# Pacing of the indirect embedding gathers on the GpSimd queue

A Trainium2 kernel in raw Bass, reviewed for correctness before it was run.

## The reference

~~~python
import numpy as np
import jax
import jax.numpy as jnp
def _softmax(x, axis=-1):
    return jax.nn.softmax(x, axis=axis)
def _gelu(x):
    return jax.nn.gelu(x, approximate=True)
def _silu(x):
    return jax.nn.silu(x)
def _sigmoid(x):
    return jax.nn.sigmoid(x)
def _layernorm(x, axis=-1, eps=1e-05):
    m = jnp.mean(x, axis=axis, keepdims=True)
    v = jnp.var(x, axis=axis, keepdims=True)
    return (x - m) / jnp.sqrt(v + eps)
def _scatter_add(tgt, idx, src, axis=0):
    return tgt.at[idx].add(src)
def _segment_sum(src, seg, n):
    return jax.ops.segment_sum(src, seg, n)
kernel_name = 'mk_rec_standalone_d1_rec_r8_9939aa'
def setup_inputs(seed: int=0):
    np.random.seed(seed)
    _w = jnp.asarray
    def _rec_inputs():
        import jax
        import jax.numpy as jnp
        _rk = jax.random.key(seed)
        r_x_dense = -0.00338568 + 1.0005 * jax.random.normal(jax.random.fold_in(_rk, 1), (1024, 13), jnp.float32)
        r_x_sparse = jnp.stack([jax.random.randint(jax.random.fold_in(jax.random.fold_in(_rk, 2), 0), (1024,), 6, 49999, jnp.int32), jax.random.randint(jax.random.fold_in(jax.random.fold_in(_rk, 2), 1), (1024,), 4, 49989, jnp.int32), jax.random.randint(jax.random.fold_in(jax.random.fold_in(_rk, 2), 2), (1024,), 0, 49999, jnp.int32), jax.random.randint(jax.random.fold_in(jax.random.fold_in(_rk, 2), 3), (1024,), 0, 49991, jnp.int32), jax.random.randint(jax.random.fold_in(jax.random.fold_in(_rk, 2), 4), (1024,), 1, 49996, jnp.int32), jax.random.randint(jax.random.fold_in(jax.random.fold_in(_rk, 2), 5), (1024,), 1, 6250, jnp.int32), jax.random.randint(jax.random.fold_in(jax.random.fold_in(_rk, 2), 6), (1024,), 0, 49994, jnp.int32), jax.random.randint(jax.random.fold_in(jax.random.fold_in(_rk, 2), 7), (1024,), 6, 49999, jnp.int32), jax.random.randint(jax.random.fold_in(jax.random.fold_in(_rk, 2), 8), (1024,), 0, 6250, jnp.int32), jax.random.randint(jax.random.fold_in(jax.random.fold_in(_rk, 2), 9), (1024,), 5, 49999, jnp.int32), jax.random.randint(jax.random.fold_in(jax.random.fold_in(_rk, 2), 10), (1024,), 2, 49994, jnp.int32), jax.random.randint(jax.random.fold_in(jax.random.fold_in(_rk, 2), 11), (1024,), 5, 49997, jnp.int32), jax.random.randint(jax.random.fold_in(jax.random.fold_in(_rk, 2), 12), (1024,), 0, 49999, jnp.int32), jax.random.randint(jax.random.fold_in(jax.random.fold_in(_rk, 2), 13), (1024,), 1, 49998, jnp.int32), jax.random.randint(jax.random.fold_in(jax.random.fold_in(_rk, 2), 14), (1024,), 1, 49994, jnp.int32), jax.random.randint(jax.random.fold_in(jax.random.fold_in(_rk, 2), 15), (1024,), 2, 6250, jnp.int32), jax.random.randint(jax.random.fold_in(jax.random.fold_in(_rk, 2), 16), (1024,), 4, 49999, jnp.int32), jax.random.randint(jax.random.fold_in(jax.random.fold_in(_rk, 2), 17), (1024,), 0, 6250, jnp.int32), jax.random.randint(jax.random.fold_in(jax.random.fold_in(_rk, 2), 18), (1024,), 1, 49998, jnp.int32), jax.random.randint(jax.random.fold_in(jax.random.fold_in(_rk, 2), 19), (1024,), 1, 49998, jnp.int32), jax.random.randint(jax.random.fold_in(jax.random.fold_in(_rk, 2), 20), (1024,), 2, 49998, jnp.int32), jax.random.randint(jax.random.fold_in(jax.random.fold_in(_rk, 2), 21), (1024,), 2, 49995, jnp.int32), jax.random.randint(jax.random.fold_in(jax.random.fold_in(_rk, 2), 22), (1024,), 3, 49998, jnp.int32), jax.random.randint(jax.random.fold_in(jax.random.fold_in(_rk, 2), 23), (1024,), 2, 49997, jnp.int32), jax.random.randint(jax.random.fold_in(jax.random.fold_in(_rk, 2), 24), (1024,), 9, 6250, jnp.int32), jax.random.randint(jax.random.fold_in(jax.random.fold_in(_rk, 2), 25), (1024,), 2, 49993, jnp.int32)], axis=1)
        return (r_x_dense, r_x_sparse)
    r_x_dense, r_x_sparse = _rec_inputs()
    def _L0_rec_setup():
        import jax, jax.numpy as jnp
        import numpy as np
        N_DENSE = 13
        N_FIELDS = 26
        VOCAB = 6250
        K = 64
        BATCH = 2048
        HID = N_FIELDS * (N_FIELDS - 1) // 2 + N_FIELDS * K + N_DENSE
        key = jax.random.key(seed)
        ks = jax.random.split(key, 7)
        x_dense = jax.random.normal(ks[0], (BATCH, N_DENSE), dtype=jnp.float32)
        x_sparse = jax.random.randint(ks[1], (BATCH, N_FIELDS), 0, VOCAB)
        lim_e = np.sqrt(6.0 / (VOCAB + K))
        emb_tables = jax.random.uniform(ks[2], (N_FIELDS, VOCAB, K), minval=-lim_e, maxval=lim_e, dtype=jnp.float32)
        lim1 = np.sqrt(1.0 / HID)
        w1 = jax.random.uniform(ks[3], (HID, HID), minval=-lim1, maxval=lim1, dtype=jnp.float32)
        b1 = jax.random.uniform(ks[4], (HID,), minval=-lim1, maxval=lim1, dtype=jnp.float32)
        w2 = jax.random.uniform(ks[5], (HID, 1), minval=-lim1, maxval=lim1, dtype=jnp.float32)
        b2 = jax.random.uniform(ks[6], (1,), minval=-lim1, maxval=lim1, dtype=jnp.float32)
        return {'x_dense': x_dense, 'x_sparse': x_sparse, 'emb_tables': emb_tables, 'w1': w1, 'b1': b1, 'w2': w2, 'b2': b2}
    _L0_rec_all = _L0_rec_setup()
    _L0_rec_in = {k: v for k, v in _L0_rec_all.items() if k in ('emb_tables', 'w1', 'b1', 'w2', 'b2')}
    del _L0_rec_all
    return {'r_x_dense': r_x_dense, 'r_x_sparse': r_x_sparse, 'L0_rec_emb_tables': _L0_rec_in['emb_tables'], 'L0_rec_w1': _L0_rec_in['w1'], 'L0_rec_b1': _L0_rec_in['b1'], 'L0_rec_w2': _L0_rec_in['w2'], 'L0_rec_b2': _L0_rec_in['b2']}
def reference(r_x_dense, r_x_sparse, L0_rec_emb_tables, L0_rec_w1, L0_rec_b1, L0_rec_w2, L0_rec_b2):
    import jax
    import jax.numpy as jnp
    def _L0_rec_ref(x_dense, x_sparse, emb_tables, w1, b1, w2, b2):
        import jax, jax.numpy as jnp
        import numpy as np
        N_DENSE = 13
        N_FIELDS = 26
        VOCAB = 6250
        K = 64
        BATCH = 2048
        HID = N_FIELDS * (N_FIELDS - 1) // 2 + N_FIELDS * K + N_DENSE
        B = x_dense.shape[0]
        field_idx = jnp.arange(N_FIELDS)
        sparse_embed = emb_tables[field_idx[None, :], x_sparse]
        z = sparse_embed.reshape(B, N_FIELDS * K)
        gram = jnp.einsum('bik,bjk->bij', sparse_embed, sparse_embed)
        iu, ju = jnp.triu_indices(N_FIELDS, k=1)
        inner = gram[:, iu, ju]
        dnn_in = jnp.concatenate([x_dense, z, inner], axis=-1)
        h = jax.nn.relu(dnn_in @ w1 + b1)
        out = jax.nn.sigmoid(h @ w2 + b2)
        return out
    y = _L0_rec_ref(r_x_dense, r_x_sparse, L0_rec_emb_tables, L0_rec_w1, L0_rec_b1, L0_rec_w2, L0_rec_b2)
    return y
_drawn_inputs = setup_inputs
def setup_inputs(seed=0):
    import zlib
    import numpy as np
    out = dict(_drawn_inputs(seed))
    spreads = {}
    factors = {'r_x_dense': 5.385,
     'L0_rec_emb_tables': 8.0,
     'L0_rec_w1': 6.286,
     'L0_rec_b1': 8.0,
     'L0_rec_w2': 7.992}
    for name, (base, spread) in spreads.items():
        noise = np.random.default_rng([zlib.crc32(name.encode()), seed]).standard_normal(out[name].shape)
        drawn = base * np.exp(spread * noise) if base else spread * noise
        out[name] = jnp.asarray(drawn.astype(out[name].dtype))
    for name, factor in factors.items():
        out[name] = (out[name] * factor).astype(out[name].dtype)
    return out
~~~

## The kernel before

This version passed the check below.

~~~python
import concourse.bass as bass
from concourse import mybir
from contextlib import ExitStack
def product_interaction_mlp_kernel(nc, x_dense, x_sparse, emb, w1, b1, w2, b2, out):
    fp32 = mybir.dt.float32
    f32r = mybir.dt.float32r
    i32 = mybir.dt.int32
    ALU = mybir.AluOpType
    ACT = mybir.ActivationFunctionType
    AX = mybir.AxisListType
    P = 128
    BATCH, DENSE = x_dense.shape
    FIELDS, VOCAB, K = emb.shape
    HID = w1.shape[0]
    TILES = BATCH // P
    GROUP = 2
    PAIRS = FIELDS * (FIELDS - 1) // 2
    FP = FIELDS // 2
    TAIL = PAIRS + DENSE + 1
    TT = -(-TAIL // P)
    KT = FP + TT
    FIRST_PAIRS = (TT - 1) * P - DENSE - 1
    FULL = (TT - 1) * P
    HEAD = 64
    REST = PAIRS - FIRST_PAIRS - HEAD
    LOW_X = HEAD + REST
    LOW_W = slice(96, 96 + REST)
    SECOND = HEAD + 3 * REST
    PAIR_ROWS = HID - PAIRS
    HALVES = 2
    CW = [502, 500]
    HW = sum(CW)
    HSTEP = HID - HW
    CHUNKS = 4
    COL = [h * HSTEP + o for h in range(HALVES) for o in (0, CW[0])]
    WIDTH = CW * HALVES
    WIDE = 3
    EARLY_PAIRS = 2
    JOINT = [[((0,), 0, 1), ((1,), 0, 1)] + [((0, 1), k, 1) for k in range(1, FP)],
             [((2, 3), k, min(2, FP - k)) for k in range(0, FP, 2)]]
    RUNS = [[(1, [0], [0]), (0, [0], [0]), (1, [0], [1]), (0, [0], [1])]]
    RUNS += [[(1, [k], [0, 1]), (0, [k], [0, 1])] for k in (1, 2, 3)]
    RUNS += [[(0, [k], [0, 1]), (1, [k], [0, 1]), (1, [k + 1], [0, 1]), (0, [k + 1], [0, 1])] for k in (4, 6, 8)]
    RUNS += [[(0, [10], [0, 1]), (1, [10], [0, 1]), (1, [11, 12], [0, 1]), (0, [11, 12], [0, 1])]]
    CLOSE = 2
    BATCHES = [(0, 3), (3, 4), (7, 4), (11, FP - 11)]
    PARTS_OF = [(0, 7), (7, FP - 7)]
    QUAD = 32
    SIDES = 4
    APART = P // SIDES
    GB = 8
    GBANKS = APART // GB
    WARM_UP = 36
    XS = 4
    LEAD = 4
    AHEAD = 2.5
    SPREAD = 0.6
    TAIL_AFTER = {(1, 0, 9): [(0, 1)], (1, 0, 10): [(0, 0)], (2, 0, 4): [(1, 0)]}
    TURN, PIECES_OF, BATCH_OF = [], [], {}
    def add_turn(pair, h, ks, kind, tiles=None, pieces_of=None):
        TURN.append((ks, [3, 2] if h and pair == 0 else [2 * h, 2 * h + 1],
                     [GROUP * pair + b for b in (range(GROUP) if tiles is None else tiles)], kind))
        PIECES_OF.append(len(TURN) - 1 if pieces_of is None else pieces_of)
    for q, turns in enumerate(RUNS):
        for h, ks, tiles in turns:
            BATCH_OF[len(TURN)] = q
            add_turn(0, h, ks, "Z", tiles, len(TURN) - 2 if q == 0 and tiles == [1] else None)
    for pair in range(1, TILES // GROUP):
        for h in range(HALVES):
            split = pair == 1 and h == 0
            last = FP if split else KT
            for ks in [[k] for k in range(last - CLOSE)] + [list(range(last - CLOSE, last))]:
                add_turn(pair, h, ks, "Z" if split else "F")
                for tail_of in TAIL_AFTER.get((pair, h, ks[-1]), []):
                    add_turn(tail_of[0], tail_of[1], list(range(FP, KT)), "E")
    TURNS = len(TURN)
    PIECE = [(u, k) for u in range(TURNS) if PIECES_OF[u] == u for k in TURN[u][0]]
    PIECES = len(PIECE)
    FIRST_PIECE = [PIECE.index((PIECES_OF[u], TURN[u][0][0])) for u in range(TURNS)]
    FREE_AFTER = [max(v for v in range(TURNS) if PIECES_OF[v] == u) + 1 for u, _ in PIECE]
    LOADS = [(m, i) for m in range(PIECES) for i in range(2 if PIECE[m][1] == KT - 1 else 1)]
    FIRST_LOAD = [LOADS.index((m, 0)) for m in range(PIECES)] + [len(LOADS)]
    def sum_in(u, t, c):
        kind = TURN[u][3]
        if kind == "Z" and c == WIDE:
            return ("C", t, BATCH_OF[u])
        return (kind, t, c)
    def sums_of(u):
        _, cs, tiles, kind = TURN[u]
        return [sum_in(u, t, c) for c in cs for t in tiles]
    LAST_OF, FIRST_OF = {}, {}
    for u in range(TURNS):
        for s in sums_of(u):
            LAST_OF[s] = u
            FIRST_OF.setdefault(s, u)
    CLOSED = [s for u in range(TURNS) for s in sums_of(u) if LAST_OF[s] == u]
    SUMS = [s for s in CLOSED if s[0] in "EF"]
    ZSUMS = [s for s in CLOSED if s[0] == "Z" or s[0] == "C" and s[2] == 0]
    ADDED = [s for s in CLOSED if s[0] == "E" or s[0] == "C" and s[2] > 0]
    SIGNALLED = [s for s in CLOSED if s != sums_of(LAST_OF[s])[-1]]
    def kept(t, c):
        return GROUP * c + t % GROUP
    PLAN = {
        ('J', 0): [-0.8, 1.0, 2.1, 5.1, 6.1, 8.9, 10.6, 13.1, 14.6, 17.1, 18.6, 20.1, 20.9, 22.4],
        ('J', 1): [25.3, 25.8, 28.6, 29.9, 33.1, 35.0, 37.4],
        ('O', 0): [15.5, 23.8],
        ('G', 0): [24.7, 24.9, 25.5, 26.2],
        ('R', 0): [28.3],
        ('X', 0): [33.4],
        ('O', 1): [28.1, 29.8],
        ('G', 1): [31.6, 31.7, 31.7, 32.5],
        ('R', 1): [33.4],
        ('X', 1): [35.2],
        ('O', 2): [35.8, 38.3],
        ('G', 2): [40.4, 41.0, 41.2, 42.5],
        ('R', 2): [44.8],
        ('X', 2): [50.7],
        ('O', 3): [44.7, 45.2],
        ('G', 3): [48.2, 48.3, 49.5, 49.6],
        ('R', 3): [50.3],
        ('X', 3): [52.2],
        ('T', 4): [51.2, 51.6, 52.8, 54.2],
        ('O', 4): [53.8, 54.8],
        ('G', 4): [56.1, 56.3, 56.8, 56.9],
        ('R', 4): [58.3],
        ('X', 4): [66.5],
        ('T', 5): [53.5, 54.0, 54.1, 56.0],
        ('O', 5): [60.1, 60.5],
        ('G', 5): [63.9, 64.4, 64.5, 65.5],
        ('R', 5): [65.9],
        ('X', 5): [67.2],
        ('T', 6): [77.4, 77.9, 81.6, 82.0],
        ('O', 6): [86.3, 87.2],
        ('G', 6): [88.7, 88.7, 88.8, 89.1],
        ('R', 6): [90.5],
        ('X', 6): [93.5],
        ('T', 7): [73.6, 73.8, 77.5, 80.1],
        ('O', 7): [91.0, 92.4],
        ('G', 7): [94.7, 95.4, 95.7, 95.7],
        ('R', 7): [96.4],
        ('X', 7): [97.5],
    }
    WARM = []
    KINDS = "JTOGRXW"
    plan = [(int(10 * u + 0.5), KINDS.index(kind), t, q, kind)
            for (kind, t), places in PLAN.items() for q, u in enumerate(places)]
    plan += [(int(10 * u + 0.5), KINDS.index("W"), i, n, "W") for i, (u, n) in enumerate(WARM)]
    EARLY, LATE, WITHIN = {}, {}, {}
    for u, _, t, q, kind in sorted(plan):
        (EARLY if u % 10 < 5 else LATE).setdefault(u // 10, []).append((kind, t, q))
        if u % 10 >= 8:
            WITHIN.setdefault(u // 10 + 1, []).append((kind, t, q))
    FIRST = -1
    ORDER = [e for u in range(FIRST, TURNS) for e in EARLY.get(u, []) + LATE.get(u, [])]
    UNIT = {e: u for u in range(FIRST, TURNS) for e in EARLY.get(u, []) + LATE.get(u, [])}
    def count(kinds, event):
        return sum(e[0] in kinds for e in ORDER[:ORDER.index(event) + 1])
    def between(u):
        return [e for e in EARLY.get(u, []) + LATE.get(u, []) if e not in WITHIN.get(u + 1, [])]
    BANKS = 8
    SEATS = [[] for _ in range(BANKS)]
    SEAT = {}
    def sit(who, b):
        for n in (b, b + 1) if who[0] == "G" else (b,):
            SEATS[n].append(who)
        SEAT[who] = b
    wide_turns = len(BATCH_OF)
    seen = {}
    for u in range(FIRST, TURNS):
        sides = [6, 7] if u < wide_turns else [4, 5, 6, 7]
        here = [s for s in sums_of(u) if FIRST_OF[s] == u] if u >= 0 else []
        for who in here + WITHIN.get(u, []) + between(u):
            kind, t, c = who
            if kind in "OR":
                continue
            if kind == "Z":
                b = GROUP * c + t % GROUP
            elif kind == "F":
                b = GROUP * (c % 2) + t % GROUP
            elif kind == "G":
                b = min(sides[::2], key=lambda n: max(seen.get(n, n - BANKS), seen.get(n + 1, n + 1 - BANKS)))
                seen[b + 1] = len(SEAT) + 1
            else:
                b = min(sides, key=lambda n: seen.get(n, n - BANKS))
            sit(who, b)
            seen[b] = len(SEAT)
    def seated_before(who):
        out = []
        for seats in SEATS:
            n = seats.index(who) if who in seats else 0
            if n and seats[n - 1] not in out:
                out.append(seats[n - 1])
        return out
    def slices_of(event):
        kind, t, q = event
        if kind == "J":
            tiles, first, n = JOINT[t][q]
            return [(b, k) for b in tiles for k in range(first, first + n)]
        first, n = BATCHES[q]
        return [(t, k) for k in range(first, first + n)]
    def slices_event(t, k):
        if t < GROUP * EARLY_PAIRS:
            return next(("J", t // GROUP, q) for q, (tiles, first, n) in enumerate(JOINT[t // GROUP])
                        if t in tiles and first <= k < first + n)
        return next(("T", t, q) for q, (first, n) in enumerate(BATCHES) if first <= k < first + n)
    GATHERS = [(b, f) for pair in range(EARLY_PAIRS) for tiles, first, n in JOINT[pair]
               for k in range(first, first + n) for b in tiles for f in (2 * k, 2 * k + 1)]
    GATHERS += [(t, f) for t in range(GROUP * EARLY_PAIRS, TILES) for f in range(FIELDS)]
    GATE, due = {}, TURNS
    for t, f in reversed(GATHERS):
        due = min(due - SPREAD, UNIT[slices_event(t, f // 2)] - AHEAD)
        GATE[(t, f)] = int(due)
    def placed(q, s):
        quad = (APART * s + GB * q) // QUAD
        m0 = GB * q % QUAD
        return slice(QUAD * quad, QUAD * (quad + 1)), slice(m0, m0 + GB)
    SPL = 6
    RAW = 4
    def turns_before(m):
        return FREE_AFTER[m - SPL] if m >= SPL else 0
    def by_act(t):
        return (0, 1, 2) if t < 4 else (0, 2)
    def act_banks(t, q):
        return sum(len(by_act(b)) for b in range(t)) + sum(g <= q for g in by_act(t))
    def dve_banks(t, q):
        return GBANKS * t + q + 1 - act_banks(t, q)
    ACT_COPIES = (0, 1, 2, 3)
    two = "p a s f b -> p f (a s) b"
    sorted_rows = "p (a s b) -> p s a b"
    emb_rows = emb.rearrange("f v k -> (f v) k")
    def row_of(i):
        return sum(FIELDS - 1 - m for m in range(i))
    with ExitStack() as ctx:
        def sb(name, shape, dt):
            return ctx.enter_context(nc.sbuf_tensor(name, shape, dt))
        def sem(name):
            return ctx.enter_context(nc.semaphore(name))
        idx = sb("idx", [P, TILES, FIELDS], i32)
        ident = sb("ident", [P, P], fp32)
        dense = sb("dense", [P, TILES, DENSE], fp32)
        w2b = sb("w2b", [P, HALVES, HW], fp32)
        b2b = sb("b2b", [TILES, 1], fp32)
        z = sb("z", [P, 2, FIELDS * K], fp32)
        x_hi = sb("x_hi", [P, XS, KT, P], f32r)
        x_lo = sb("x_lo", [P, XS, KT, P], f32r)
        pair_u = sb("pair_u", [P, APART // 2, SIDES, QUAD, 2], f32r)
        pair_v = sb("pair_v", [P, APART // 2, SIDES, QUAD, 2], f32r)
        gram = sb("gram", [P, QUAD, FIELDS], fp32)
        square = sb("square", [P, FIELDS, QUAD], fp32)
        wrap = gram[:].bitcast(i32).rearrange("p (t m) f -> p t (m f)", t=QUAD)[:, 0:TILES, :]
        base = square[:].bitcast(i32).rearrange("p f m -> p (f m)").rearrange("p (t f) -> p t f", f=FIELDS)[:, 0:TILES, :]
        tail = sb("tail", [P, (TT + 1) * P], fp32)
        tail_head = tail[:, FULL:FULL + 3 * HEAD].rearrange("p (c h) -> p c h", c=3)
        tail_rest = tail[:, FULL + 3 * HEAD:FULL + 3 * HEAD + 3 * REST].rearrange("p (c r) -> p c r", c=3)
        w_raw = sb("w_raw", [P, RAW, HW], fp32)
        w_hi = sb("w_hi", [P, SPL, HW], f32r)
        w_lo = sb("w_lo", [P, SPL, HW], f32r)
        zpart = sb("zpart", [P, GROUP * CHUNKS, CW[0]], fp32)
        weighed = sb("weighed", [P, CW[0]], mybir.dt.bfloat16)
        parts = sb("parts", [P, TILES * CHUNKS], fp32)
        logits = sb("logits", [P, TILES], fp32)
        y = sb("y", [TILES, P], fp32)
        early = sb("early", [P, 1], fp32)
        ps = ctx.enter_context(nc.psum_tensor("ps", [P, BANKS, 512], fp32))
        idx_in = sem("idx_in")
        idx_rest = sem("idx_rest")
        dense_in = sem("dense_in")
        w2_in = sem("w2_in")
        b2_in = sem("b2_in")
        w_in = [sem(f"w_in{j}") for j in range(RAW)]
        base_done = sem("base_done")
        ident_zero = sem("ident_zero")
        ident_done = sem("ident_done")
        idx_step = sem("idx_step")
        idx_done = sem("idx_done")
        w2_zero = sem("w2_zero")
        gathered_j = [[sem(f"gathered_j{p}_{q}") for q in range(len(JOINT[p]))] for p in range(EARLY_PAIRS)]
        gathered = [[sem(f"gathered{z}_{q}") for q in range(len(BATCHES))] for z in range(2)]
        transposed = sem("transposed")
        x_hi_done = sem("x_hi_done")
        x_lo_done = sem("x_lo_done")
        pairs_act = sem("pairs_act")
        pairs_dve = sem("pairs_dve")
        gram_made = sem("gram_made")
        gram_act = sem("gram_act")
        gram_dve = sem("gram_dve")
        pad_zero = sem("pad_zero")
        turned = sem("turned")
        tail_done = sem("tail_done")
        w_hi_done = sem("w_hi_done")
        w_lo_done = sem("w_lo_done")
        w_used = sem("w_used")
        sum_made = sem("sum_made")
        zpart_done = sem("zpart_done")
        added = sem("added")
        weighed_done = sem("weighed_done")
        sum_done = sem("sum_done")
        y_made = sem("y_made")
        y_done = sem("y_done")
        out_done = sem("out_done")
        block = ctx.enter_context(nc.Block())
        def ahead(u):
            return [m for m in range(2, PIECES) if max(PIECE[m][0] - LEAD, turns_before(m) - 1, 0) == u]
        def bank(event):
            return ps[:, SEAT[event], :]
        def transfers(n):
            m, i = LOADS[n]
            return {FP: 4, KT - 1: 7 if i else 2}.get(PIECE[m][1], 1)
        def wanted(t, q, s):
            b = SEAT[("G", t, q)]
            of = ps[QUAD * s:QUAD * (s + 1), b:b + 2, :].rearrange("p n (m c) -> p (n m) c", c=P)
            of = of[:, :, QUAD * s:QUAD * (s + 1)].rearrange("p m (r k) -> p m r k", r=2)
            rows, at = placed(q, s)
            return gram[rows, at, :].rearrange("p m (k r) -> p m r k", r=2), of[:, :, :, 0:FP]
        def raw_count(m):
            return 16 * sum(transfers(i) for i in range(m % RAW, m + 1, RAW))
        def raw(n):
            return w_raw[0:SECOND if LOADS[n][1] else P, n % RAW, :]
        def high_of(n):
            m, i = LOADS[n]
            return w_lo[0:SECOND, m % SPL, :] if i else w_hi[:, m % SPL, :]
        def sum_ended(engine, s):
            if s in SIGNALLED:
                engine.wait_ge(sum_made, SIGNALLED.index(s) + 1)
            else:
                engine.wait_ge(w_used, LAST_OF[s] + 1)
        @block.sync
        def _(sp):
            by_tile = x_sparse.rearrange("(t p) f -> p t f", p=P)
            sp.dma_start(idx[:, 0:GROUP, :], by_tile[:, 0:GROUP, :]).then_inc(idx_in, 16)
            def load(n):
                (m, i), slot = LOADS[n], n % RAW
                u, k = PIECE[m]
                lo = min(COL[c] for c in TURN[u][1])
                cols = slice(lo, lo + HW)
                if n >= RAW:
                    sp.wait_ge(w_lo_done, n - RAW + 1)
                def put(at, first, count):
                    sp.dma_start(w_raw[at:at + count, slot, :], w1[first:first + count, cols]).then_inc(w_in[slot], 16)
                if k < FP:
                    put(0, DENSE + P * k, P)
                elif k == FP:
                    put(0, 0, DENSE)
                    sp.dma_start(w_raw[DENSE:DENSE + 1, slot, :], b1[cols].unsqueeze(0)).then_inc(w_in[slot], 16)
                    n = P - DENSE - 1
                    put(DENSE + 1, PAIR_ROWS, n // 16 * 16)
                    put(DENSE + 1 + n // 16 * 16, PAIR_ROWS + n // 16 * 16, n % 16)
                elif k < KT - 1:
                    put(0, PAIR_ROWS + P * (k - FP) - DENSE - 1, P)
                else:
                    put(0, PAIR_ROWS + FIRST_PAIRS, HEAD)
                    if i == 0:
                        put(HEAD, PAIR_ROWS + FIRST_PAIRS, HEAD)
                    else:
                        for c in range(3):
                            at = HEAD + REST * c
                            put(at, HID - REST, 16)
                            put(at + 16, HID - REST + 16, REST - 16)
            load(0)
            sp.dma_start(idx[:, GROUP:TILES, :], by_tile[:, GROUP:TILES, :]).then_inc(idx_rest, 16)
            for n in range(1, 6):
                load(n)
            for n in range(6, len(LOADS)):
                if n == 26:
                    sp.wait_ge(w2_zero, 1)
                    for h in range(HALVES):
                        o = 2 if h else 0
                        sp.dma_start(w2b[:, h, o:HW],
                                     w2[h * HSTEP + o:h * HSTEP + HW, :].rearrange("n o -> o n")
                                     .broadcast_to([P, HW - o])).then_inc(w2_in, 16)
                    sp.dma_start(b2b[:], b2.unsqueeze(0).broadcast_to([TILES, 1])).then_inc(b2_in, 16)
                if n == 14:
                    for b in range(2):
                        for s in range(SIDES):
                            sp.dma_start(dense[APART * s + b:APART * (s + 1):2, :, :],
                                         x_dense.rearrange("(t a s b) d -> s b a t d", a=APART // 2, s=SIDES, b=2)[s, b]
                                         ).then_inc(dense_in, 16)
                load(n)
            sp.wait_ge(y_done, 1)
            sp.dma_start(out.rearrange("(t p) o -> t (p o)", p=P), y[:]).then_inc(out_done, 16)
            sp.wait_ge(out_done, 16)
        @block.gpsimd
        def _(pool):
            nc.gpsimd.iota(base[:], pattern=[[0, TILES], [VOCAB, FIELDS]], base=0,
                           channel_multiplier=0).then_inc(base_done, 1)
            nc.gpsimd.memset(ident[:], 0.0).then_inc(ident_zero, 1)
            pool.wait_ge(ident_zero, 1)
            nc.gpsimd.affine_select(out=ident[:], in_=ident[:], compare_op=ALU.not_equal, fill=1.0, base=0,
                                    pattern=[[-1, P]], channel_multiplier=1).then_inc(ident_done, 1)
            def landed(n):
                t, f = GATHERS[n]
                event = slices_event(t, f // 2)
                if t < GROUP * EARLY_PAIRS:
                    done, earlier = gathered_j[event[1]][event[2]], 0
                else:
                    done, earlier = gathered[t % 2][event[2]], 2 * BATCHES[event[2]][1] * (t // GROUP - EARLY_PAIRS)
                mine = sum(1 for b, g in GATHERS[:n + 1] if slices_event(b, g // 2) == event)
                pool.wait_ge(done, 16 * (earlier + mine))
            def gather(t, k, done):
                for f in (2 * k, 2 * k + 1):
                    n = GATHERS.index((t, f))
                    if GATE[(t, f)] > 0:
                        pool.wait_ge(w_used, GATE[(t, f)])
                    if n and n % 4 == 0:
                        landed(n - 1)
                    pool.indirect_dma_start(
                        out=z[:, t % 2, K * f:K * (f + 1)], out_offset=None, in_=emb_rows,
                        in_offset=bass.IndirectOffsetOnAxis(ap=idx[:, t, f:f + 1], axis=0),
                    ).then_inc(done, 16)
            pool.wait_ge(idx_done, 1)
            for pair in range(EARLY_PAIRS):
                if pair == 1:
                    pool.wait_ge(idx_done, 2)
                for q, (tiles, first, n) in enumerate(JOINT[pair]):
                    if pair:
                        pool.wait_ge(transposed, count("JTX", slices_event(tiles[-1] - GROUP, first + n - 1)))
                    for k in range(first, first + n):
                        for t in tiles:
                            gather(t, k, gathered_j[pair][q])
            for t in range(GROUP * EARLY_PAIRS, TILES):
                for q, (first, n) in enumerate(BATCHES):
                    pool.wait_ge(transposed, count("JTX", slices_event(t - GROUP, first + n - 1)))
                    for k in range(first, first + n):
                        gather(t, k, gathered[t % 2][q])
        @block.tensor
        def _(pe):
            def bank_free(who):
                for before in seated_before(who):
                    kind, t, q = before
                    if kind == "G" and q in by_act(t):
                        pe.wait_ge(gram_act, act_banks(t, q))
                    elif kind == "G":
                        pe.wait_ge(gram_dve, dve_banks(t, q))
                    elif kind in "JTX":
                        pe.wait_ge(x_lo_done, count("JTX", before))
                    elif kind == "Z" or kind == "C" and q == 0:
                        pe.wait_ge(zpart_done, ZSUMS.index(before) + 1)
                    elif kind in "CE":
                        pe.wait_ge(added, ADDED.index(before) + 1)
                    elif kind == "F":
                        pe.wait_ge(weighed_done, SUMS.index(before) + 1)
            def keep_warm(t, n):
                bank_free(("W", t, n))
                for _ in range(n):
                    nc.tensor.matmul(bank(("W", t, n))[:, 0:P], ident[:], ident[:], start=True, stop=True)
            def transpose_z(event):
                kind, t, q = event
                slices = slices_of(event)
                if kind == "J":
                    pe.wait_ge(gathered_j[t][q], 16 * 2 * len(slices))
                else:
                    pe.wait_ge(gathered[t % 2][q], 16 * 2 * len(slices) * (t // GROUP - EARLY_PAIRS + 1))
                bank_free(event)
                for j, (b, k) in enumerate(slices):
                    last = nc.tensor.transpose(bank(event)[:, P * j:P * (j + 1)],
                                               z[:, b % 2, P * k:P * (k + 1)], ident[:])
                last.then_inc(transposed, 1)
            def pair_products(t, q):
                if q == 0:
                    if t == 0:
                        pe.wait_ge(pad_zero, 1)
                    pe.wait_ge(pairs_act, len(PARTS_OF) * (t + 1))
                    pe.wait_ge(pairs_dve, len(PARTS_OF) * (t + 1))
                bank_free(("G", t, q))
                for g in range(GB):
                    row, b = GB * q + g, SEAT[("G", t, q)] + g // 4
                    last = nc.tensor.matmul(
                        ps[:, b, P * (g % 4):P * (g % 4 + 1)],
                        pair_u[:, row // 2, :, :, row % 2].rearrange("p s f -> p (s f)"),
                        pair_v[:, row // 2, :, :, row % 2].rearrange("p s f -> p (s f)"), start=True, stop=True)
                last.then_inc(gram_made, 1)
            def transpose_tail(t):
                pe.wait_ge(tail_done, t + 1)
                bank_free(("X", t, 0))
                for j in range(TT + 1):
                    last = nc.tensor.transpose(bank(("X", t, 0))[:, P * j:P * (j + 1)].rearrange(sorted_rows, s=SIDES, b=2),
                                               tail[:, P * j:P * (j + 1)], ident[:])
                last.then_inc(transposed, 1)
            def multiply(m):
                ks, cs, tiles, kind = TURN[m]
                lo = min(COL[c] for c in cs)
                def wait_x(done, t, k):
                    if k < FP and k == slices_of(slices_event(t, k))[0][1]:
                        pe.wait_ge(done, count("JTX", slices_event(t, k)))
                    if k == FP:
                        pe.wait_ge(done, count("JTX", ("X", t, 0)))
                def into(c, t):
                    return ps[:, SEAT[sum_in(m, t, c)], 0:WIDTH[c]]
                def of_w(w, c, k):
                    slot, at = (FIRST_PIECE[m] + ks.index(k)) % SPL, COL[c] - lo
                    return w[0:SECOND if k == KT - 1 and w is w_lo else P, slot, at:at + WIDTH[c]]
                def high_parts(c, t, k):
                    s = sum_in(m, t, c)
                    first = FIRST_OF[s] == m and k == ks[0]
                    if first:
                        bank_free(s)
                    wait_x(x_hi_done, t, k)
                    hi = x_hi[:, t % XS, k, :]
                    nc.tensor.matmul(into(c, t), hi, of_w(w_hi, c, k), start=first, stop=False)
                    if k < KT - 1:
                        nc.tensor.matmul(into(c, t), hi, of_w(w_lo, c, k), start=False, stop=False)
                def low_part(c, t, k):
                    s = sum_in(m, t, c)
                    end = LAST_OF[s] == m and k == ks[-1]
                    wait_x(x_lo_done, t, k)
                    if k < KT - 1:
                        low, by = x_lo[:, t % XS, k, :], of_w(w_hi, c, k)
                    else:
                        low, by = x_lo[0:SECOND, t % XS, k, :], of_w(w_lo, c, k)
                    last = nc.tensor.matmul(into(c, t), low, by, start=False, stop=end)
                    if end and s in SIGNALLED:
                        last.then_inc(sum_made, 1)
                    return last
                pe.wait_ge(w_hi_done, FIRST_LOAD[FIRST_PIECE[m] + len(ks)])
                pe.wait_ge(w_lo_done, FIRST_LOAD[FIRST_PIECE[m] + len(ks)])
                if LAST_OF[sums_of(m)[0]] == m or LAST_OF[sums_of(m)[-1]] == m:
                    for c in cs:
                        for t in tiles:
                            for k in ks:
                                high_parts(c, t, k)
                                last = low_part(c, t, k)
                        if c == cs[0]:
                            work_within(m)
                else:
                    for c in cs:
                        for t in tiles:
                            high_parts(c, t, ks[0])
                    work_within(m)
                    for c in cs:
                        for t in tiles:
                            last = low_part(c, t, ks[0])
                last.then_inc(w_used, 1)
            PARTS = {"J": lambda t, q: transpose_z(("J", t, q)), "T": lambda t, q: transpose_z(("T", t, q)),
                     "G": pair_products, "R": lambda t, q: None,
                     "X": lambda t, _: transpose_tail(t), "O": lambda t, q: None, "W": keep_warm}
            def work_within(u):
                for kind, t, q in WITHIN.get(u, []):
                    PARTS[kind](t, q)
            pe.wait_ge(ident_done, 1)
            for _ in range(WARM_UP):
                nc.tensor.matmul(ps[:, BANKS - 1, 0:P], ident[:], ident[:], start=True, stop=True)
            for u in range(FIRST, TURNS):
                if u >= 0:
                    multiply(u)
                for kind, t, q in between(u):
                    PARTS[kind](t, q)
            pe.wait_ge(sum_done, 1)
            nc.tensor.transpose(ps[0:TILES, BANKS - 1, 0:P], logits[:], ident[:]).then_inc(y_made, 1)
        @block.scalar
        def _(act):
            def split_piece(m):
                if turns_before(m):
                    act.wait_ge(w_used, turns_before(m))
                for n in range(FIRST_LOAD[m], FIRST_LOAD[m + 1]):
                    act.wait_ge(w_in[n % RAW], raw_count(n))
                    nc.scalar.copy(high_of(n), raw(n)).then_inc(w_hi_done, 1)
            def high_z(event):
                kind, t, _ = event
                slices = slices_of(event)
                act.wait_ge(transposed, count("JTX", event))
                (t, k), n = slices[0], slices[-1][1] - slices[0][1] + 1
                b = len(slices) // n
                nc.scalar.copy(x_hi[:, t % XS:t % XS + b, k:k + n, :],
                               bank(event)[:, 0:b * n * P].rearrange("p (t k b) -> p t k b", t=b, b=P)
                               ).then_inc(x_hi_done, 1)
            def pair_operands(t, q):
                first, n = PARTS_OF[q]
                if q == 0 and t >= 1:
                    act.wait_ge(gram_made, GBANKS * t)
                act.wait_ge(x_hi_done, count("JTX", slices_event(t, first + n - 1)))
                for par in range(2):
                    high = x_hi[K * par:K * (par + 1), t % XS, first:first + n, :].rearrange(
                        "p f (g b) -> p f g b", b=2)
                    at = QUAD // 2 * par + first
                    nc.scalar.copy(pair_u[0:K, :, :, at:at + n, :].rearrange(two), high)
                    if t in ACT_COPIES:
                        nc.scalar.copy(pair_v[K:2 * K, :, :, at:at + n, :].rearrange(two), high)
                    last = nc.scalar.mul(pair_v[0:K, :, :, at:at + n, :].rearrange(two),
                                         high.bitcast(fp32), 0.5)
                last.then_inc(pairs_act, 1)
            def read_pairs(t, q):
                if q in by_act(t):
                    if q == by_act(t)[0] and t >= 1:
                        act.wait_ge(turned, t)
                    act.wait_ge(gram_made, GBANKS * t + q + 1)
                    for s in range(SIDES):
                        to, of = wanted(t, q, s)
                        last = nc.scalar.copy(to, of)
                    last.then_inc(gram_act, 1)
            def high_tail(t):
                act.wait_ge(transposed, count("JTX", ("X", t, 0)))
                nc.scalar.copy(x_hi[:, t % XS, FP:KT, :].rearrange("p k b -> p (k b)"),
                               bank(("X", t, 0))[:, 0:TT * P])
                nc.scalar.copy(x_lo[:, t % XS, KT - 1, :], bank(("X", t, 0))[:, TT * P:(TT + 1) * P]
                               ).then_inc(x_hi_done, 1)
            def keep_z_part(s):
                kind, t, c = s
                c = WIDE if kind == "C" else c
                sum_ended(act, s)
                if kind == "Z" and t >= GROUP:
                    act.wait_ge(weighed_done, SUMS.index(("E", t - GROUP, c)) + 1)
                nc.scalar.copy(zpart[:, kept(t, c), 0:WIDTH[c]], ps[:, SEAT[s], 0:WIDTH[c]]
                               ).then_inc(zpart_done, 1)
            PARTS = {"J": lambda t, q: high_z(("J", t, q)), "T": lambda t, q: high_z(("T", t, q)),
                     "O": pair_operands, "G": read_pairs, "R": lambda t, q: None,
                     "W": lambda t, q: None,
                     "X": lambda t, _: high_tail(t)}
            act.wait_ge(ident_done, 1)
            nc.scalar.activation(early[:], ident[:, 0:1], ACT.Sigmoid)
            for m in range(2):
                split_piece(m)
            for u in range(FIRST, TURNS):
                for s in ZSUMS:
                    if LAST_OF[s] == u:
                        keep_z_part(s)
                for kind, t, q in EARLY.get(u, []):
                    PARTS[kind](t, q)
                for m in ahead(u):
                    split_piece(m)
                for kind, t, q in LATE.get(u, []):
                    PARTS[kind](t, q)
            act.wait_ge(b2_in, 16)
            act.wait_ge(y_made, 1)
            nc.scalar.activation(y[:], ps[0:TILES, BANKS - 1, 0:P], ACT.Sigmoid, bias=b2b[:]).then_inc(y_done, 1)
        @block.vector
        def _(dve):
            def make_rows(tiles, loaded, step):
                dve.wait_ge(loaded, 16)
                i, w = idx[:, tiles, :], wrap[:, tiles, :]
                nc.vector.tensor_scalar(w, i, 0, VOCAB, ALU.is_lt, ALU.mult).then_inc(idx_step, 1)
                dve.wait_ge(idx_step, step + 1)
                nc.vector.tensor_tensor(i, i, w, ALU.add).then_inc(idx_step, 1)
                dve.wait_ge(idx_step, step + 2)
                nc.vector.tensor_scalar(i, i, VOCAB - 1, 0, ALU.min, ALU.max).then_inc(idx_step, 1)
                dve.wait_ge(idx_step, step + 3)
                dve.wait_ge(base_done, 1)
                nc.vector.tensor_tensor(i, i, base[:, tiles, :], ALU.add).then_inc(idx_done, 1)
            make_rows(slice(0, GROUP), idx_in, 0)
            nc.vector.memset(tail[:, FULL + P + SECOND:], 0.0)
            nc.vector.memset(tail[:, DENSE:DENSE + 1], 1.0)
            nc.vector.memset(w2b[:, 1, 0:2], 0.0).then_inc(w2_zero, 1)
            def split_piece(m):
                for n in range(FIRST_LOAD[m], FIRST_LOAD[m + 1]):
                    dve.wait_ge(w_hi_done, n + 1)
                    high, low = high_of(n), w_lo[:, m % SPL, :]
                    if PIECE[m][1] == KT - 1:
                        at = LOW_W if LOADS[n][1] else slice(HEAD, P)
                        high, low = high[at, :], high[at, :]
                    else:
                        at = slice(0, P)
                    nc.vector.tensor_tensor(low, raw(n)[at, :], high, ALU.subtract).then_inc(w_lo_done, 1)
            def low_z(event):
                kind, t, _ = event
                slices = slices_of(event)
                dve.wait_ge(x_hi_done, count("JTX", event))
                (t, k), n = slices[0], slices[-1][1] - slices[0][1] + 1
                b = len(slices) // n
                nc.vector.tensor_tensor(x_lo[:, t % XS:t % XS + b, k:k + n, :],
                                        bank(event)[:, 0:b * n * P].rearrange("p (t k b) -> p t k b", t=b, b=P),
                                        x_hi[:, t % XS:t % XS + b, k:k + n, :],
                                        ALU.subtract).then_inc(x_lo_done, 1)
            def pair_operands(t, q):
                first, n = PARTS_OF[q]
                if q == 0 and t >= 1:
                    dve.wait_ge(gram_made, GBANKS * t)
                dve.wait_ge(x_lo_done, count("JTX", slices_event(t, first + n - 1)))
                for par in range(2):
                    at = QUAD // 2 * par + first
                    for pairs, x in ((pair_u, x_lo), (pair_v, x_hi))[0:1 if t in ACT_COPIES else 2]:
                        last = nc.vector.tensor_copy(
                            pairs[K:2 * K, :, :, at:at + n, :].rearrange("p a s f b -> p (a s) f b"),
                            x[K * par:K * (par + 1), t % XS, first:first + n, :].rearrange(
                                "p f (g b) -> p g f b", b=2))
                last.then_inc(pairs_dve, 1)
            def read_pairs(t, q):
                if q not in by_act(t):
                    if t >= 1:
                        dve.wait_ge(turned, t)
                    dve.wait_ge(gram_made, GBANKS * t + q + 1)
                    for s in range(SIDES):
                        to, of = wanted(t, q, s)
                        last = nc.vector.tensor_copy(to, of)
                    last.then_inc(gram_dve, 1)
            def make_tail(t):
                if t == 0:
                    dve.wait_ge(dense_in, 16 * 2 * SIDES)
                dve.wait_ge(gram_act, act_banks(t, GBANKS - 1))
                dve.wait_ge(gram_dve, dve_banks(t, GBANKS - 1))
                nc.vector.transpose(square[:].rearrange("p j (k r) -> p j r k", r=2),
                                    gram[:].rearrange("p (r m) j -> p j r m", r=2)).then_inc(turned, 1)
                if t >= 1:
                    dve.wait_ge(transposed, count("JTX", ("X", t - 1, 0)))
                nc.vector.tensor_copy(tail[:, 0:DENSE], dense[:, t, :])
                dve.wait_ge(turned, t + 1)
                for i in range(FIELDS - 1):
                    for lo, hi in ((0, FIRST_PAIRS), (FIRST_PAIRS, PAIRS - REST), (PAIRS - REST, PAIRS)):
                        first, end = max(lo, row_of(i)), min(hi, row_of(i + 1))
                        if first >= end:
                            continue
                        j, n = i + 1 + first - row_of(i), end - first
                        right, below = square[:, i, j:j + n], square[:, j:j + n, i]
                        if lo == 0:
                            to = tail[:, DENSE + 1 + first:DENSE + 1 + end]
                        else:
                            right = right.unsqueeze(1).broadcast_to([P, 3, n])
                            below = below.unsqueeze(1).broadcast_to([P, 3, n])
                            to = (tail_rest if hi == PAIRS else tail_head)[:, :, first - lo:end - lo]
                        last = nc.vector.tensor_tensor(to, right, below, ALU.add)
                last.then_inc(tail_done, 1)
            def low_tail(t):
                dve.wait_ge(x_hi_done, count("JTX", ("X", t, 0)))
                nc.vector.tensor_tensor(x_lo[:, t % XS, FP:KT - 1, :].rearrange("p k b -> p (k b)"),
                                        bank(("X", t, 0))[:, 0:FULL],
                                        x_hi[:, t % XS, FP:KT - 1, :].rearrange("p k b -> p (k b)"),
                                        ALU.subtract)
                last = x_lo[0:LOW_X, t % XS, KT - 1, :]
                nc.vector.tensor_tensor(last, bank(("X", t, 0))[0:LOW_X, TT * P:(TT + 1) * P], last,
                                        ALU.subtract).then_inc(x_lo_done, 1)
            def add_kept(s):
                kind, t, c = s
                c = WIDE if kind == "C" else c
                whole = zpart[:, kept(t, c), 0:WIDTH[c]]
                if kind == "C" and s[2] > 1 or kind == "E" and c == WIDE:
                    before = ("C", t, (s[2] if kind == "C" else len(RUNS)) - 1)
                    dve.wait_ge(added, ADDED.index(before) + 1)
                else:
                    dve.wait_ge(zpart_done, ZSUMS.index(("C", t, 0) if kind == "C" else ("Z", t, c)) + 1)
                sum_ended(dve, s)
                nc.vector.tensor_tensor(whole, ps[:, SEAT[s], 0:WIDTH[c]], whole, ALU.add).then_inc(added, 1)
                return whole
            def second_layer(s):
                kind, t, c = s
                n = SUMS.index(s)
                if n == 0:
                    dve.wait_ge(w2_in, 32)
                if kind == "E":
                    acc = add_kept(s)
                    dve.wait_ge(added, ADDED.index(s) + 1)
                else:
                    acc = ps[:, SEAT[s], 0:WIDTH[c]]
                    sum_ended(dve, s)
                if n:
                    dve.wait_ge(weighed_done, n)
                at = CW[0] * (c % 2)
                nc.vector.scalar_tensor_tensor(
                    out=weighed[:, 0:WIDTH[c]], in0=acc, scalar=0.0,
                    in1=w2b[:, c // 2, at:at + WIDTH[c]], op0=ALU.max, op1=ALU.mult,
                    accum_out=parts[:, CHUNKS * t + c:CHUNKS * t + c + 1]).then_inc(weighed_done, 1)
            PARTS = {"J": lambda t, q: low_z(("J", t, q)), "T": lambda t, q: low_z(("T", t, q)),
                     "O": pair_operands, "G": read_pairs, "R": lambda t, _: make_tail(t),
                     "W": lambda t, q: None,
                     "X": lambda t, _: low_tail(t)}
            split_piece(0)
            for pairs in (pair_u, pair_v):
                pads = pairs[:].bitcast(fp32).rearrange("p a s (r k) b -> p (a s) r (k b)", r=2)
                last = nc.vector.memset(pads[:, :, :, 2 * FP:], 0.0)
            last.then_inc(pad_zero, 1)
            split_piece(1)
            make_rows(slice(GROUP, TILES), idx_rest, 3)
            for u in range(FIRST, TURNS):
                for s in CLOSED:
                    if LAST_OF[s] == u and s in SUMS:
                        second_layer(s)
                    elif LAST_OF[s] == u and s in ADDED:
                        add_kept(s)
                for kind, t, q in EARLY.get(u, []):
                    PARTS[kind](t, q)
                for m in ahead(u):
                    split_piece(m)
                for kind, t, q in LATE.get(u, []):
                    PARTS[kind](t, q)
            dve.wait_ge(weighed_done, len(SUMS))
            nc.vector.tensor_reduce(out=logits[:], in_=parts[:].rearrange("p (t c) -> p t c", c=CHUNKS),
                                    axis=AX.X, op=ALU.add).then_inc(sum_done, 1)
_INS = ['r_x_dense', 'r_x_sparse', 'L0_rec_emb_tables', 'L0_rec_w1', 'L0_rec_b1', 'L0_rec_w2', 'L0_rec_b2']
_OUTS = [((1024, 1), 'float32')]
def kernel(**inputs):
    import numpy as _np
    import concourse.bacc as _bacc
    from concourse import mybir as _mybir
    from concourse.bass_utils import run_bass_kernel_spmd as _run
    nc = _bacc.Bacc("TRN2", target_bir_lowering=False, num_devices=1)
    arrays, args = {}, []
    for name in _INS:
        a = _np.ascontiguousarray(inputs[name])
        arrays[f"in_{name}_dram"] = a
        args.append(nc.dram_tensor(f"in_{name}_dram", a.shape, _mybir.dt.from_np(a.dtype), kind="ExternalInput").ap())
    for i, (shape, dtype) in enumerate(_OUTS):
        dt = _mybir.dt.from_np(_np.dtype(dtype))
        args.append(nc.dram_tensor(f"out_{i}_dram", shape, dt, kind="ExternalOutput").ap())
    product_interaction_mlp_kernel(nc, *args)
    r = _run(nc, [arrays], core_ids=[0])
    return r.results[0]["out_0_dram"]
~~~

## The change

The GpSimd program issues 208 indirect DMAs that fetch embedding rows into `z`, and it limits how many are outstanding at once. The earlier version drained the queue before every fourth gather. This version uses a sliding window instead: from the third gather on, each waits until the gather two places before it has landed. Two transfers stay in flight and the queue is never emptied just to pace it.

~~~diff
--- before.py
+++ after.py
@@ -400,10 +400,10 @@
                 for f in (2 * k, 2 * k + 1):
                     n = GATHERS.index((t, f))
                     if GATE[(t, f)] > 0:
                         pool.wait_ge(w_used, GATE[(t, f)])
-                    if n and n % 4 == 0:
-                        landed(n - 1)
+                    if n >= 2:
+                        landed(n - 2)
                     pool.indirect_dma_start(
                         out=z[:, t % 2, K * f:K * (f + 1)], out_offset=None, in_=emb_rows,
                         in_offset=bass.IndirectOffsetOnAxis(ap=idx[:, t, f:f + 1], axis=0),
                     ).then_inc(done, 16)
~~~

## The check

The check is the build for the chip, then a run in the instruction-level simulator with its race detector on. The run must end, and the outputs must be finite and agree with the reference within bounds. The ways it can end:

A. it passes
B. a data race: two accesses to the same memory (SBUF, PSUM or DRAM) that nothing orders, a PSUM bank conflict among them
C. a semaphore race: a wait that different increments can meet, or an increment or clear that is not ordered with a wait and can change what the wait sees
D. deadlock or hang: instructions wait on each other for ever, whether the build finds the cycle, the simulator stops, or the run times out
E. NaN or inf turns up in an output or on the way
F. wrong values: finite, but they differ from the reference by more than the check allows
G. a read of memory that was never written or still holds another tile's data, or an access out of bounds
H. the build refuses the kernel: no space, an operand or instruction that the hardware rules do not allow, or a check of the builder such as low-precision accumulation
I. the chip stops the program with an error

## The review, before the run

Only the pacing wait in `gather` changes. Engine programs, SBUF and PSUM layouts and arithmetic are those of the version that passed.

**Order and indices.** `GATHERS` lists pair, joint group, k, tile and field in the order the GpSimd loops issue them, then the late tiles in field order. `n = GATHERS.index((t, f))` is therefore the issue position. `landed(n - 2)` always names a gather already issued, and `n >= 2` avoids a negative index. Safe.

**Deadlock.** The new wait depends only on a DMA issued earlier on the same engine, and that DMA needs nothing further. The `GATE` and `transposed` waits are unchanged. No new cycle.

**Data in `z`.** TensorE still waits for an event's full count: `16 * 2 * len(slices)` for joint events, and the cumulative form for `gathered[t % 2][q]`. Reuse of a `z` half is still guarded by `pool.wait_ge(transposed, ...)`. No reader relies on `landed`, so values, NaN and unwritten reads are unaffected.

**In-flight depth.** At most two gathers are meant to be outstanding, against about four before. Descriptor space is no tighter.

**Semaphore counts (the doubtful place).** `landed` waits for `16 * (earlier + mine)` on the semaphore of the gather's event, where `mine` counts that event's gathers up to the named one. Every gather of an event adds 16 to that one semaphore.

The old call `landed(n - 1)` ran before gather n was issued. It asked for everything issued so far on that semaphore, so one set of increments could meet it. The new call leaves gather n-1 in flight, often on the same semaphore:

- n=2: gathers (0,0) and (0,1) are both issued on `gathered_j0_0`. The wait is `>= 16`, and either gather's increment, or a mixture, can meet it.
- n=3: the wait is `>= 32` on the same semaphore, which is the full count, so it is sound.
- n=4: the wait is `>= 16` on `gathered_j0_1` with (1,0) and (1,1) both issued. Ambiguous again.
- n=6, 7, 8: the waits are 16, 32 and 48 on `gathered_j0_2`, each with one more gather of that event outstanding.

Events hold 2, 4, 6 or 8 gathers. A wait is exact only when gather n-2 is the last of its event. There are 37 events (14 + 7 + 16), and the very last gather is never named. So 36 of the 206 pacing waits are exact and 170 are intermediate.

Nothing orders the two completions. Sharing the GpSimd queue does not: the Trainium skill's DMA page says a DMA's increments come separately from up to 16 engines. It adds that two transfers in flight on one semaphore can satisfy the earlier one's threshold with the later one's increments. A `GATE` wait between them delays issue but orders no completion.

Elsewhere the kernel avoids this. `w_in` has one semaphore per raw slot, and a slot is reloaded only after `w_lo_done`. `idx_in` and `idx_rest` are separate. `dense_in` and `w2_in` are waited at their totals. The changed wait is the only one that asks for a partial count of outstanding DMAs.

No data depends on the ambiguous wait, so the numbers would probably be right. The race detector is on, however, and a threshold that different increments can meet is a semaphore race in its own right. The first candidate is n=2. It would pass if the detector treats DMAs of one queue as completing in order, or ignores waits that guard no data.

**Least trust:** `landed(n - 2)` while gather n-1 increments the same `done`. A sound window of two would need alternating semaphores for neighbouring gathers, or waits only at full issued counts.

Chances: A 0.16, B 0.03, C 0.76, D 0.02, E 0.003, F 0.007, G 0.005, H 0.01, I 0.005.

Forecast: C.

## The result

The version failed with a semaphore race.

~~~text
SemaphoreRace: Pool (I-434) waits for semaphore $115 gathered_j0_0 >= 16, which can be met by Pool (I-428) (incremented it to 16) and also by Pool (I-431) (incremented it to 32): on hardware the wait may pass after either.
~~~

## The repair

A later version passed the same check. Against the failing version:

~~~diff
--- before.py
+++ after.py
@@ -261,6 +261,7 @@
         logits = sb("logits", [P, TILES], fp32)
         y = sb("y", [TILES, P], fp32)
         early = sb("early", [P, 1], fp32)
+        pause = sb("pause", [P, 1], fp32)
         ps = ctx.enter_context(nc.psum_tensor("ps", [P, BANKS, 512], fp32))
         idx_in = sem("idx_in")
         idx_rest = sem("idx_rest")
@@ -298,6 +299,7 @@
         y_made = sem("y_made")
         y_done = sem("y_done")
         out_done = sem("out_done")
+        paused = sem("paused")
         block = ctx.enter_context(nc.Block())
         def ahead(u):
             return [m for m in range(2, PIECES) if max(PIECE[m][0] - LEAD, turns_before(m) - 1, 0) == u]
@@ -387,26 +389,16 @@
             pool.wait_ge(ident_zero, 1)
             nc.gpsimd.affine_select(out=ident[:], in_=ident[:], compare_op=ALU.not_equal, fill=1.0, base=0,
                                     pattern=[[-1, P]], channel_multiplier=1).then_inc(ident_done, 1)
-            def landed(n):
-                t, f = GATHERS[n]
-                event = slices_event(t, f // 2)
-                if t < GROUP * EARLY_PAIRS:
-                    done, earlier = gathered_j[event[1]][event[2]], 0
-                else:
-                    done, earlier = gathered[t % 2][event[2]], 2 * BATCHES[event[2]][1] * (t // GROUP - EARLY_PAIRS)
-                mine = sum(1 for b, g in GATHERS[:n + 1] if slices_event(b, g // 2) == event)
-                pool.wait_ge(done, 16 * (earlier + mine))
             def gather(t, k, done):
                 for f in (2 * k, 2 * k + 1):
-                    n = GATHERS.index((t, f))
                     if GATE[(t, f)] > 0:
                         pool.wait_ge(w_used, GATE[(t, f)])
-                    if n >= 2:
-                        landed(n - 2)
                     pool.indirect_dma_start(
                         out=z[:, t % 2, K * f:K * (f + 1)], out_offset=None, in_=emb_rows,
                         in_offset=bass.IndirectOffsetOnAxis(ap=idx[:, t, f:f + 1], axis=0),
                     ).then_inc(done, 16)
+                    nc.gpsimd.memset(pause[:], 0.0).then_inc(paused, 1)
+                    pool.wait_ge(paused, GATHERS.index((t, f)) + 1)
             pool.wait_ge(idx_done, 1)
             for pair in range(EARLY_PAIRS):
                 if pair == 1:
~~~

## Which parts matter

Each of these was run through the same check:

- only the part of the repair at lines 264 to 264 (from `ps = ctx.enter_context(nc.psum_tensor("ps", [P, BANKS, 512], fp32))`) of the failing version: failed with a semaphore race, as before
- only the part of the repair at lines 301 to 301 (from `block = ctx.enter_context(nc.Block())`) of the failing version: failed with a semaphore race, as before
- only the part of the repair at lines 390 to 405 (from `def landed(n):`) of the failing version: passed the check

## Why

**The lines.** The failing version paces the gathers with `if n >= 2:` and `landed(n - 2)`. `landed` ends in `pool.wait_ge(done, 16 * (earlier + mine))`, where `done` is the semaphore of the whole event. Every gather of that event ends in `.then_inc(done, 16)` on it. At the wait, gather n-1 has been issued and may also be on that semaphore.

**The arithmetic of the message.** The first entry of `JOINT[0]` is `((0,), 0, 1)`: tile 0, k = 0, fields 0 and 1. So `gathered_j0_0` receives exactly two increments of 16.

- n = 0 issues gather (0, 0) and n = 1 issues gather (0, 1). Neither waits on a landing.
- n = 2 calls `landed(0)`. Here `earlier` is 0 and `mine` is 1, so the wait is `gathered_j0_0 >= 16`.
- n = 3 calls `landed(1)`, which asks for 32.

Only the n = 2 call makes GpSimd wait for 16 on this semaphore. The message names that wait as I-434. In issue order, I-428, which took the count to 16, is gather (0, 0), and I-431, which took it to 32, is gather (0, 1). Either increment could have come first and met the threshold, and no line orders the two completions. Whether I-434 is a separate wait or one carried by the next instruction is not shown, and it does not matter.

**Why the earlier version passed.** Before each n above 0 divisible by 4 it called `landed(n - 1)`. That asked for every increment so far issued on the event's semaphore, so the threshold could be reached only when all of them had landed. Moving the target back one place turned full counts into partial ones. By count, 170 of the 206 new waits are partial. The tool reported one of them; the others are read from the code.

**What the repair does.** The runs of parts decide:

- The part at lines 390 to 405 passed alone. It removes `landed`, the `n = GATHERS.index((t, f))` line and the `if n >= 2:` wait. It ends before `pool.indirect_dma_start(`, so it does not include the new memset and wait.
- Adding only `pause = sb(...)`, or only `paused = sem(...)`, failed as before.

So deleting the wait removes the fault. This is a cure and not a disguise: no wait for a partial count of outstanding gathers is left, and no reader of `z` used it. TensorE still waits for the full count of each event, for example `pe.wait_ge(gathered_j[t][q], 16 * 2 * len(slices))`. GpSimd still waits on `transposed` before it reuses a half of `z`.

**What has nothing to do with it.** `pause`, `paused`, `nc.gpsimd.memset(pause[:], 0.0).then_inc(paused, 1)` and `pool.wait_ge(paused, ...)` play no part in the cure. They space out issue on GpSimd. Each wait there has a single increment outstanding, so it is unambiguous, but it says nothing about whether a gather has landed.

**What the cure gives up.** No wait now follows the landing of a named gather. `transposed` still bounds those in flight, but only through the reuse of `z`, whose two halves hold 52 gathers; `GATE` ties issue to the matmuls. A window of two could be kept by alternating two semaphores between neighbouring gathers, with TensorE waiting on both (not run).

**Not settled.** The runs do not show whether up to 52 gathers in flight is harmless on a chip or how the versions compare in speed.

## On a chip

The early pass can happen on a chip: the Trainium skill's DMA page says that each transfer's increments arrive separately from its engines, so two transfers in flight on one semaphore can together meet a threshold meant for the first. By the code the harm here would be confined to pacing, because `landed` guards no data and TensorE waits for full counts before it reads `z`. No run on a chip is shown.

## The review in hindsight

The review named the fault, the letter and the first place. The deciding step was to ask what else was outstanding on the semaphore at the moment of the wait: "The new call leaves gather n-1 in flight, often on the same semaphore". It then worked out n = 2 with numbers: "The wait is `>= 16`, and either gather's increment, or a mixture, can meet it." The tool's message says of `gathered_j0_0` that either gather's increment can meet the wait; it does not speak of a mixture.

It also separated two questions that are easily merged: whether any data depends on the wait, and whether the wait itself is well defined. It answered no to the first and still forecast C. It compared the old `landed(n - 1)`, a full issued count, with the new partial one, which explains why the version before passed with the same helper.

The remaining doubt, whether the detector "ignores waits that guard no data", is answered by the result: it does not. No real flaw shows.

## What to carry to other kernels

When a wait on DMA completions is changed to target an earlier transfer, list every increment that can be outstanding on that semaphore at the wait. If the threshold is below the count they would bring it to and nothing orders their completions, different increments can meet it; the race detector rejected that here although no data depended on the wait. Issue order on one queue does not order completions, so wait for the full issued count or give each transfer in flight its own semaphore. A sliding window over a semaphore shared by a group is where a wait that used to cover every increment issued on it can become a partial one.
